# A change to a kernel

A Trainium2 kernel in raw Bass. Each change is traced through the code before it is run; then its result is given, and at the end why.

## The inputs

From the reference program:

~~~python
kernel_name = 'mk_recurrent_d1_jaxref_r2_12dc44'
~~~

The reference program's inputs, by name, type and shape:

~~~text
L0_attn_x: float32 [4, 1024, 1024]
L0_attn_qkv_w: float32 [3072, 1024]
L0_attn_qkv_norm_w: float32 [1024]
L0_attn_proj_w: float32 [1024, 1024]
L0_attn_proj_norm_w: float32 [1024]
L0_attn_norm_w: float32 [1024]
L0_attn_s: float32 [16]
L0_ffn_weight: float32 [1024, 1024]
L0_ffn_bias: float32 [1024]
~~~

## The kernel

This version passes the check below. Parts that the changes do not touch are left out, as marked.

~~~python
from contextlib import ExitStack
import concourse.bass as bass
from concourse import mybir
ALU = mybir.AluOpType
ACT = mybir.ActivationFunctionType
AX_X = mybir.AxisListType.X
F32 = mybir.dt.float32
F32R = mybir.dt.float32r
F16 = mybir.dt.float16
F8 = mybir.dt.float8e4
P = 128
BANK = 512
T = 128
CHUNKS = 2
BT = CHUNKS * T
LN_EPS = 1e-5
NORM_EPS = 1e-6
F32_EPS = 2.0 ** -23
QKV_CLIP = 1e-5
FFN_EPS = 1e-10
MAGIC = 1.5 * 2.0 ** 23
Y_SCALE = 2.0 ** 10
class Stage:
    def __init__(self, nc, ctx, name, step=1):
        self.sem, self.step, self.count = ctx.enter_context(nc.semaphore(name)), step, 0
    def mark(self, instruction):
        instruction.then_inc(self.sem, self.step)
        self.count += self.step
        return self, self.count
class Waits:
    def __init__(self):
        self.seen = {}
    def __call__(self, name, engine, *marks):
        for mark in marks:
            if mark is None:
                continue
            stage, value = mark
            if self.seen.get((name, id(stage)), 0) < value:
                engine.wait_ge(stage.sem, value)
                self.seen[(name, id(stage))] = value
def program(nc, x, qkv_w, qkv_norm_w, proj_w, proj_norm_w, norm_w, decay, ffn_w, ffn_b, out):
    batch, seq, C = x.shape
    H = decay.shape[0]
    D = C // H
    NCB = C // P
    HALF = C // BANK
    CPH = NCB // HALF
    NB = batch * seq // BT
    NCHUNK = seq // T
    assert 2 * D == P and T == P and C == HALF * BANK and seq % BT == 0
    PR = NCB
    x_rows = x.rearrange("b n c -> (b n) c")
    out_rows = out.rearrange("b n c -> (b n) c")
    with ExitStack() as ctx:
        def sb(name, shape, dt=F32):
            return ctx.enter_context(nc.sbuf_tensor(name, shape, dt))
        def ps(name, shape):
            return ctx.enter_context(nc.psum_tensor(name, shape, F32))
        def stage(name, step=1):
            return Stage(nc, ctx, name, step)
        wait_for = Waits()
        def pe_wait(*m): wait_for("pe", nc.tensor, *m)
        def dve_wait(*m): wait_for("dve", nc.vector, *m)
        def act_wait(*m): wait_for("act", nc.scalar, *m)
        def pool_wait(*m): wait_for("pool", nc.gpsimd, *m)
        def sync_wait(*m): wait_for("sync", nc.sync, *m)
        pe, dve, act, pool, sync = nc.tensor, nc.vector, nc.scalar, nc.gpsimd, nc.sync
        last_on_pool = [None]
        def on_pool(stage, issue):
            pool_wait(last_on_pool[0])
            last_on_pool[0] = stage.mark(issue())
            return last_on_pool[0]
# ... lines 73 to 75 left out
        xt = sb("xt", [P, 2, CHUNKS, C])
        y = sb("y", [P, C])
        a_hi = sb("a_hi", [P, NCB, BT], F16)
        a_lo = sb("a_lo", [P, NCB, BT], F16)
        b_hi = sb("b_hi", [P, NCB, BT], F16)
        b_lo = sb("b_lo", [P, NCB, BT], F16)
        b_full = sb("b_full", [P, 2, CPH, P])
        gate = sb("gate", [P, CHUNKS, C])
        Q_OFF, K_OFF = 0, PR * BT * 2
        V_OFF = K_OFF + PR * BT
        O_OFF = V_OFF + CHUNKS * C
        QL_OFF = O_OFF
        ST_OFF = QL_OFF + 2 * C
        SM_OFF = ST_OFF + 2 * PR * P
        NSC = C // (2 * T)
        SQ_OFF = SM_OFF + NSC * 2 * T
        RAW = (SQ_OFF + 2 * BANK) // C
        arena = sb("arena", [P, RAW * C])
        o_hi = sb("o_hi", [P, CHUNKS, PR, T], F32R)
        o_lo = sb("o_lo", [P, CHUNKS, PR, T], F32R)
# ... lines 96 to 102 left out
        sq = arena[:, SQ_OFF:RAW * C].rearrange("p (k r t) -> p k r t", k=2, r=CPH)
        raw = arena[:, :].rearrange("p (n c) -> p n c", c=C)
        sq_sum = sb("sq_sum", [P, 2, HALF, 2, T])
# ... lines 106 to 108 left out
        ident = sb("ident", [P, P])
# ... lines 110 to 113 left out
        cols = sb("cols", [P, 3, NCB])
# ... lines 115 to 124 left out
        NG = 3
        ring = ps("ring", [P, NG, BANK])
# ... lines 127 to 129 left out
        ring_free = [()] * NG
        ring_at = [0]
        def ring_bank():
            b = ring_at[0] % NG
            ring_at[0] += 1
            pe_wait(*ring_free[b])
            return b
        const_dma = [stage(f"const_dma{i}", 16) for i in range(7)]
# ... lines 138 to 146 left out
        dve_const = stage("dve_const")
# ... lines 148 to 169 left out
        neg_s = dve_const.mark(dve.tensor_scalar(s_pair[:, :], s_pair[:, :], -1.0, None, ALU.mult))
        act_wait(d_pos, neg_s, t_iota, e_iota)
        for h in range(H):
            mask_exp = act_const.mark(act.activation(mask[:, h, :], diff, ACT.Exp, scale=s_tok[:, h:h + 1]))
# ... lines 174 to 195 left out
        cols_ready = dve_const.mark(dve.tensor_tensor(cols[:, 1, :], cols[:, 1, :], cols[:, 1, :], ALU.mult))
        def over_tokens(col, n):
            return col.unsqueeze(2).to_broadcast([P, col.shape[1], n])
        w_dma = [stage(f"w_dma{i}", 16) for i in range(RAW)]
# ... lines 200 to 210 left out
        def load_more():
            while rows_to_load and not held[rows_to_load[0][3]]:
                key, w, tile, slot = rows_to_load.pop(0)
                held[slot], slot_of[key] = True, slot
                sync_wait(raw_free[slot])
                loaded_mark[slot] = w_dma[slot].mark(sync.dma_start(raw[:, slot, :], w[tile * P:(tile + 1) * P, :]))
        def release(slot, mark):
            raw_free[slot], held[slot] = mark, False
            load_more()
        w_abs_act = stage("w_abs_act")
        junk_mark = [None]
        def sum_rows(key, col):
            slot = slot_of[key]
            if col % 2:
                act_wait(loaded_mark[slot], junk_mark[0])
                mark = junk_mark[0] = w_abs_act.mark(act.activation(
                    o_ps[:, :, :, :].rearrange("p k r t -> p (k r t)"), raw[:, slot, :], ACT.Abs,
                    accum_out=wsum[:, col:col + 1]))
            else:
                dve_wait(loaded_mark[slot])
                mark = w_abs.mark(dve.tensor_reduce(wsum[:, col:col + 1], raw[:, slot, :], AX_X, ALU.add,
                                                    apply_absolute_value=True))
            if key[0] == "qkv_sum":
                release(slot, mark)
        def matrix_mean(which, first, n, clip):
            dve_wait((w_abs, w_abs.count), (w_abs_act, w_abs_act.count))
            tot = w_total.mark(dve.tensor_reduce(wtot[:, which:which + 1], wsum[:, first:first + n], AX_X, ALU.add))
            b = ring_bank()
            pe_wait(tot, mean_all)
            summed = w_sum_ps.mark(pe.matmul(ring[:, b, 0:1], mean_sq[:, :], wtot[:, which:which + 1],
                                             start=True, stop=True))
            dve_wait(summed)
            scale, inv = wscale[:, 2 * which:2 * which + 1], wscale[:, 2 * which + 1:2 * which + 2]
            mark = w_total.mark(dve.tensor_scalar(scale, ring[:, b, 0:1], 1.0 / (n * P), clip, ALU.mult, ALU.max))
            ring_free[b] = (mark,)
            dve_wait(mark)
            mark = w_total.mark(dve.tensor_scalar(inv, scale, FFN_EPS if which == 0 else 0.0, None, ALU.add))
            dve_wait(mark)
            return w_total.mark(dve.reciprocal(inv, inv))
        turn = [0]
        w_round_pool = stage("w_round_pool")
        def round_rows(key, which, scaled):
            slot, inv = slot_of[key], wscale[:, 2 * which + 1:2 * which + 2]
            if slot % 2:
                pool_wait(scaled, loaded_mark[slot])
                rounded = on_pool(w_round_pool, lambda: pool.tensor_scalar(raw[:, slot, :], raw[:, slot, :], inv, MAGIC,
                                                                           ALU.mult, ALU.add))
            else:
                act_wait(scaled, loaded_mark[slot])
                rounded = w_round.mark(act.activation(raw[:, slot, :], raw[:, slot, :], ACT.Copy, scale=inv, bias=MAGIC))
            dve_wait(rounded)
            return w_clip.mark(dve.tensor_scalar(raw[:, slot, :], raw[:, slot, :], MAGIC - 1.0, MAGIC + 1.0,
                                                 ALU.max, ALU.min))
        def turn_rows(key, clipped, dest, tile):
            slot = slot_of[key]
            fits = None if dest is proj_q else False
            pe_wait(clipped, ident_ready)
            marks = []
            for half in range(HALF):
                b = ring_bank()
                for j in range(CPH):
                    cb = half * CPH + j
                    ins = pe.transpose(ring[:, b, j * P:(j + 1) * P], raw[:, slot, cb * P:(cb + 1) * P], ident[:, :])
                turned = w_turned.mark(ins)
                to = dest[:, half * CPH:(half + 1) * CPH, tile * P:(tile + 1) * P]
                bank = ring[:, b, :].rearrange("p (j t) -> p j t", j=CPH)
                turn[0] += 1
                if turn[0] % 2:
                    act_wait(turned)
                    mark = w_out_act.mark(act.activation(to, bank, ACT.Copy, bias=-MAGIC, saturate=fits))
                else:
                    dve_wait(turned)
                    mark = w_out_dve.mark(dve.tensor_scalar(to, bank, -MAGIC, None, ALU.add, saturate=fits))
                ring_free[b] = (mark,)
                marks.append(mark)
            release(slot, turned)
            return marks
        AHEAD = 2
        def quantise(name, tiles, which, scaled, dest, after=lambda n, ready: None):
            clipped, ready = {}, {}
            for n in range(len(tiles) + AHEAD):
                if n < len(tiles):
                    clipped[n] = round_rows((name, tiles[n]), which, scaled)
                if n >= AHEAD:
                    t = tiles[n - AHEAD]
                    ready[t] = turn_rows((name, t), clipped[n - AHEAD], dest, t)
                    after(n - AHEAD, ready)
            return tuple(ready[tiles[-1]])
        mean_all = dve_const.mark(dve.memset(mean_sq[:, :], 1.0 / C))
        x_dma = [[stage(f"x_dma{s}{c}", 16) for c in range(CHUNKS)] for s in range(2)]
        out_dma = [[stage(f"out_dma{s}{c}", 16) for c in range(CHUNKS)] for s in range(2)]
        x_loaded, stored = {}, {}
        def load_x(i):
            for c in range(CHUNKS):
                row = (i * CHUNKS + c) * T
                sync_wait(stored.get((i - 2, c)))
                x_loaded[i, c] = x_dma[i % 2][c].mark(sync.dma_start(xt[:, i % 2, c, :], x_rows[row:row + T, :]))
        load_x(0)
        QKV_TILES = 3 * NCB
        rows_to_load += [(("ffn", t), ffn_w, t, t) for t in range(NCB)]
        rows_to_load += [(("proj", t), proj_w, t, (NCB + t) % RAW) for t in range(NCB)]
        summed_first = list(range(RAW, QKV_TILES))
        rows_to_load += [(("qkv_sum", t), qkv_w, t, (2 * NCB + n) % RAW) for n, t in enumerate(summed_first)]
        kept = [*range(RAW - 2, RAW), *range(RAW - 2)]
        rows_to_load += [(("qkv", t), qkv_w, t, t) for t in kept]
        FREE_FROM = 3 * PR * BT // C + 0
        rows_to_load += [(("qkv", t), qkv_w, t, FREE_FROM + (t - RAW) % (RAW - FREE_FROM)) for t in summed_first]
        load_more()
        load_x(1)
        st_ln = stage("ln_small")
        st_lnp = stage("ln_pool")
        st_y = stage("y_done")
        st_yt = stage("y_turned")
        st_ahi = stage("a_hi_done")
        st_alo = stage("a_lo_done")
        st_bf = stage("b_full_done")
        st_bhi = stage("b_hi_done")
        st_blo = stage("b_lo_done")
        st_ffn = stage("ffn_ps")
        st_z = stage("z_done")
        st_gate = stage("gate_done")
        st_qk = stage("qk_ps")
        st_q = stage("q_done")
        st_k = stage("k_done")
        st_v_ps = stage("v_ps")
        st_v = stage("v_done")
        st_ql = stage("q_decay_done")
# ... lines 338 to 345 left out
        st_sq = stage("sq_done")
        st_on = stage("sq_weighted")
        st_red = stage("sq_summed")
        st_ohi = stage("o_hi_done")
        st_olo = stage("o_lo_done")
        st_ss = stage("sq_total_ps")
        st_gs = stage("gamma_small")
        st_gp = stage("gamma_pool")
        st_pr = stage("proj_ps")
        st_m = stage("gated")
        st_add = stage("out_done")
        done = {}
        def norm_stats(i, c):
            k = ln[:, (i % 2) * CHUNKS + c, :]
            src = xt[:, i % 2, c, :]
            dve_wait(x_loaded[i, c], done.get(("y", i - 2, c)), done.get(("z", i - 2, c)))
            for half in range(HALF):
                m = st_ln.mark(dve.bn_stats(k[:, 6 * half:6 * half + 6], src[:, half * BANK:(half + 1) * BANK]))
            dve_wait(m)
            m = st_ln.mark(dve.bn_aggr(k[:, 12:14], k[:, 0:12]))
            dve_wait(m)
            var, a, b = k[:, 13:14], k[:, 14:15], k[:, 15:17]
            m = st_ln.mark(dve.tensor_scalar(a, var, LN_EPS, None, ALU.add))
            dve_wait(m)
            m = st_ln.mark(dve.scalar_tensor_tensor(out=b, in0=a.to_broadcast([P, 2]), scalar=F32_EPS,
                                                    in1=var.to_broadcast([P, 2]), op0=ALU.mult, op1=ALU.add))
            pool_wait(m, halves_ready, ffn_scaled)
            m = on_pool(st_lnp, lambda: pool.tensor_tensor(k[:, 17:20], k[:, 14:17], halves[:, 0:3], ALU.pow))
            pool_wait(m)
            rho = on_pool(st_lnp, lambda: pool.tensor_scalar(k[:, 20:21], k[:, 18:19], Y_SCALE, None, ALU.mult))
            m = on_pool(st_lnp, lambda: pool.tensor_tensor(k[:, 21:22], k[:, 17:18], k[:, 19:20], ALU.mult))
            pool_wait(m)
            beta = on_pool(st_lnp, lambda: pool.tensor_tensor(k[:, 22:23], k[:, 21:22], wscale[:, 6:7], ALU.mult))
            done["rho", i, c], done["beta", i, c] = rho, beta
        def normalise(i, c):
            k = ln[:, (i % 2) * CHUNKS + c, :]
            dve_wait(done["rho", i, c], done.get("y_read"))
            done["y", i, c] = st_y.mark(dve.tensor_scalar(y[:, :], xt[:, i % 2, c, :], k[:, 12:13], k[:, 20:21],
                                                          ALU.subtract, ALU.mult))
        def turn_y(i, c):
            pe_wait(done["y", i, c], ident_ready)
            ts = slice(c * T, (c + 1) * T)
            for half in range(HALF):
                b = ring_bank()
                for j in range(CPH):
                    cb = half * CPH + j
                    ins = pe.transpose(ring[:, b, j * P:(j + 1) * P], y[:, cb * P:(cb + 1) * P], ident[:, :])
                turned = st_yt.mark(ins)
                done["y_read"] = turned
                bank = ring[:, b, :].rearrange("p (j t) -> p j t", j=CPH)
                hs = slice(half * CPH, (half + 1) * CPH)
                act_wait(turned, done.get(("ffn", i - 1, c)))
                hi = st_ahi.mark(act.activation(a_hi[:, hs, ts], bank, ACT.Copy))
                dve_wait(hi, cols_ready)
                st_alo.mark(dve.tensor_tensor(a_lo[:, hs, ts], bank, a_hi[:, hs, ts], ALU.subtract))
                full = b_full[:, half, :, :]
                dve_wait(done.get(("b_lo", half)))
                wide = st_bf.mark(dve.tensor_tensor(full, bank, over_tokens(cols[:, 0, hs], T), ALU.mult))
                ring_free[b] = (wide,)
                act_wait(wide, done.get(("v_ps", i - 1, c)))
                bhi = st_bhi.mark(act.activation(b_hi[:, hs, ts], full, ACT.Copy))
                dve_wait(bhi)
                done["b_lo", half] = st_blo.mark(dve.tensor_tensor(b_lo[:, hs, ts], full, b_hi[:, hs, ts], ALU.subtract))
            done["a", i, c] = (st_alo, st_alo.count)
            done["b", i, c] = (st_blo, st_blo.count)
        def ffn(i, c, half):
            ts = slice(c * T, (c + 1) * T)
            cs = slice(half * BANK, (half + 1) * BANK)
            pe_wait(done["a", i, c], *ffn_weights)
            b = ring_bank()
            for cb in range(NCB):
                for part in (a_hi, a_lo):
                    ins = pe.matmul(ring[:, b, :], part[:, cb, ts], ffn_q[:, cb, cs],
                                    start=(cb == 0 and part is a_hi), stop=(cb == NCB - 1 and part is a_lo))
            summed = st_ffn.mark(ins)
            done["ffn", i, c] = summed
            dve_wait(summed, done["beta", i, c], c_bias, done.get(("out", i - 1, c)))
            z = st_z.mark(dve.scalar_tensor_tensor(
                out=gate[:, c, cs], in0=ring[:, b, :], scalar=ln[:, (i % 2) * CHUNKS + c, 22:23],
                in1=bias[:, cs], op0=ALU.mult, op1=ALU.add))
            done["z", i, c] = z
            ring_free[b] = (z,)
            act_wait(z)
            done["gate", i, c, half] = st_gate.mark(act.activation(gate[:, c, cs], gate[:, c, cs], ACT.Silu))
        def project_qk(i, j):
            pe_wait(*(done["b", i, c] for c in range(CHUNKS)), *qkv_ready[2 * j], *qkv_ready[2 * j + 1])
            b = ring_bank()
            for e in range(2):
                o = (2 * j + e) * P
                for cb in range(NCB):
                    for part in (b_hi, b_lo):
                        ins = pe.matmul(ring[:, b, e * BT:(e + 1) * BT], qkv_q[:, cb, o:o + P], part[:, cb, :],
                                        start=(cb == 0 and part is b_hi), stop=(cb == NCB - 1 and part is b_lo))
            summed = st_qk.mark(ins)
            act_wait(summed, alpha_ready)
            if 2 * j < PR:
                act_wait(done.get(("scores", i - 1, CHUNKS - 1)), done.get(("q_decay", i - 1, CHUNKS - 1, HALF - 1)),
                         raw_free[j])
                for e in range(2):
                    rows = slice(e * D, (e + 1) * D)
                    bank = ring[rows, b, :].rearrange("p (r c t) -> p r c t", r=2, c=CHUNKS)
                    m = st_q.mark(act.activation(q_diag[rows, 2 * j:2 * j + 2, :, e * T:(e + 1) * T], bank, ACT.Copy,
                                                 scale=wscale[rows, 7:8]))
                done["q", i, 2 * j // CPH] = m
            else:
                r = 2 * j - PR
                act_wait(done.get(("scores", i - 1, CHUNKS - 1)), done.get(("k_turned", i - 1)),
                         raw_free[(K_OFF + r * BT) // C])
                bank = ring[:, b, :].rearrange("p (r t) -> p r t", r=2)
                m = st_k.mark(act.activation(k_t[:, r:r + 2, :], bank, ACT.Copy, scale=wscale[:, 7:8]))
                done["k", i] = m
            ring_free[b] = (m,)
        def project_v(i, c, half):
            per_half = BANK // P
            first_tile = 2 * NCB + half * per_half
            ts = slice(c * T, (c + 1) * T)
            pe_wait(*(m for t in range(first_tile, first_tile + per_half) for m in qkv_ready[t]))
            b = ring_bank()
            cs = slice(half * BANK, (half + 1) * BANK)
            for cb in range(NCB):
                for part in (b_hi, b_lo):
                    ins = pe.matmul(ring[:, b, :], part[:, cb, ts],
                                    qkv_q[:, cb, 2 * C + half * BANK:2 * C + (half + 1) * BANK],
                                    start=(cb == 0 and part is b_hi), stop=(cb == NCB - 1 and part is b_lo))
            summed = st_v_ps.mark(ins)
            act_wait(summed, alpha_ready, done.get(("o", i - 1, c, HALF - 1)), raw_free[V_OFF // C + c])
            m = st_v.mark(act.activation(v_tok[:, c, cs], ring[:, b, :], ACT.Copy, scale=wscale[:, 7:8]))
            ring_free[b] = (m,)
            done["v", i, c] = m
            done["v_ps", i, c] = summed
        def decay_q(i, c, half):
            if (i * CHUNKS + c) % NCHUNK == 0:
                done["q_decay", i, c, half] = done.get("q_decay_last")
                return
            hs = slice(half * CPH, (half + 1) * CPH)
            pool_wait(done["q", i, half], tables_ready, done.get(("q_decay_read", half)))
            for e in range(2):
                rows = slice(e * D, (e + 1) * D)
                m = on_pool(st_ql, lambda: pool.tensor_tensor(q_decay[rows, hs, :], q_diag[rows, hs, c, e * T:(e + 1) * T],
                                                  lam_q[rows, hs, :], ALU.mult))
            done["q_decay", i, c, half] = done["q_decay_last"] = m
        at = {"score": 0, "o": 0, "state": 0}
        def attention(i, c, beside):
# ... lines 489 to 493 left out
            def scores(r):
                k = at["score"]
                at["score"] += 1
                pe_wait(done["k", i], done["q", i, 0], done["q", i, 1], done.get(("score_free", k % 2)))
                summed = st_sc.mark(pe.matmul(score_ps[:, k % 2, 0:2 * T], k_t[:, r, ts], q_diag[:, r, c, :],
                                              start=True, stop=True))
                done["scores", i, c] = summed
                dve_wait(summed, mask_ready, done.get(("masked_read", k % NSC)))
                m = st_scm.mark(dve.tensor_tensor(scores_m[:, k % NSC, :].rearrange("p (e t) -> p e t", e=2),
                                                  score_ps[:, k % 2, 0:2 * T].rearrange("p (e t) -> p e t", e=2),
                                                  mask[:, 2 * r:2 * r + 2, :], ALU.mult))
                done["score_free", k % 2] = m
                masked[r] = (k % NSC, m)
            def turn_k():
                for half in range(HALF):
                    b = ring_bank()
                    for j in range(CPH):
                        ins = pe.transpose(ring[:, b, j * P:(j + 1) * P], k_t[:, half * CPH + j, ts], ident[:, :])
                    turned = st_kt.mark(ins)
                    heads = 2 * CPH
                    dve_wait(turned, tables_ready, done.get("kv"))
                    m = st_kl.mark(dve.tensor_tensor(
                        k_decay[:, half * BANK:(half + 1) * BANK].rearrange("p (h d) -> p h d", d=D),
                        ring[:, b, :].rearrange("p (h d) -> p h d", d=D),
                        lam_k[:, half * heads:(half + 1) * heads].unsqueeze(2).to_broadcast([P, heads, D]), ALU.mult))
                    ring_free[b] = (m,)
                    done["k_decay"] = m
                done["k_turned", i] = turned
            def update_state():
                pe_wait(done["k_decay"], done["v", i, c], done.get("kv_free"))
                for r in range(PR):
                    for e in range(2):
                        hs = slice(r * P + e * D, r * P + (e + 1) * D)
                        ins = pe.matmul(kv_ps[e * D:(e + 1) * D, r, :], k_decay[:, hs], v_tok[:, c, hs],
                                        start=True, stop=True)
                done["kv"] = st_kv.mark(ins)
            def decay_state(cross_before):
                if first:
                    return [None, None]
                marks = []
                for e in range(2):
                    rows, cs = slice(e * D, (e + 1) * D), slice(e * D, (e + 1) * D)
                    pool_wait(done["state"], cross_before, tables_ready)
                    marks.append(on_pool(st_sd, lambda: pool.tensor_tensor(
                        state[rows, new, :, cs], state[rows, old, :, cs],
                        lam_T[rows, :].unsqueeze(2).to_broadcast([D, PR, D]), ALU.mult)))
                return marks
            def add_state(decayed, cross_before):
                for e in range(2):
                    rows, cs = slice(e * D, (e + 1) * D), slice(e * D, (e + 1) * D)
                    to = state[rows, new, :, cs]
                    if first:
                        dve_wait(done["kv"], state_zero, cross_before)
                        m = st_s.mark(dve.tensor_copy(to, kv_ps[rows, :, :]))
                    else:
                        dve_wait(done["kv"], decayed[e])
                        m = st_s.mark(dve.tensor_tensor(to, to, kv_ps[rows, :, :], ALU.add))
                done["state_next"] = done["kv_free"] = m
            def outputs(r):
                k = at["o"]
                half, slot = r // CPH, r % CPH
                if slot == 0:
                    pe_wait(*done.get(("o_free", k % 2), ()))
                if not first:
                    pe_wait(done["q_decay", i, c, half], done["state"])
                    done["cross"] = st_o.mark(pe.matmul(o_ps[:, k % 2, slot, :], state[:, old, r, :],
                                                        q_decay[:, r, :], start=True, stop=False,
                                                        skip_group_check=True))
                    done["q_decay_read", half] = done["cross"]
                buf, m = masked[r]
                pe_wait(m, done["v", i, c])
                for e in range(2):
                    ins = pe.matmul(o_ps[e * D:(e + 1) * D, k % 2, slot, :],
                                    v_tok[:, c, r * P + e * D:r * P + (e + 1) * D],
                                    scores_m[:, buf, e * T:(e + 1) * T], start=first, stop=True,
                                    skip_group_check=True)
                summed = st_o.mark(ins)
                done["masked_read", buf] = summed
                if slot < CPH - 1:
                    return
                done["o", i, c, half] = summed
                at["o"] += 1
                hs = slice(half * CPH, (half + 1) * CPH)
                o = o_ps[:, k % 2, :, :]
                act_wait(summed, done.get("sq_read"))
                squared = st_sq.mark(act.activation(sq[:, 0, :, :], o, ACT.Square, scale=float(D) ** -0.5))
                act_wait(done.get(("proj", i - 1, c)), cols_ready)
                for j in range(CPH):
                    hi = st_ohi.mark(act.activation(o_hi[:, c, half * CPH + j, :], o[:, j, :], ACT.Copy,
                                                    scale=cols[:, 2, half * CPH + j:half * CPH + j + 1]))
                dve_wait(hi, squared)
                for j in range(CPH):
                    r2 = half * CPH + j
                    lo = st_olo.mark(dve.scalar_tensor_tensor(
                        out=o_lo[:, c, r2, :], in0=o[:, j, :], scalar=cols[:, 2, r2:r2 + 1],
                        in1=o_hi[:, c, r2, :].bitcast(F32), op0=ALU.mult, op1=ALU.subtract))
                done["o_free", k % 2] = (lo,)
                done["o_lo_c", i, c] = lo
                dve_wait(done.get("sq_read"))
                weighted = st_on.mark(dve.tensor_tensor(sq[:, 1, :, :], sq[:, 0, :, :], over_tokens(cols[:, 1, hs], T),
                                                        ALU.mult))
                dve_wait(weighted, done.get(("sq_total", c)))
                for kind in range(2):
                    done["sq_read"] = st_red.mark(dve.tensor_reduce(
                        sq_sum[:, c, half, kind, :], sq[:, kind, :, :].rearrange("p r t -> p t r"), AX_X, ALU.add))
                done["red_c", i, c] = done["sq_read"]
            cross_before = done.get("cross")
            scores(0)
            scores(1)
            if not last:
                decayed = decay_state(cross_before)
                turn_k()
            for r in range(PR):
                if r % 2 == 0 and beside:
                    beside.pop(0)()
                if r == 2 and not last:
                    update_state()
                if r == 5 and not last:
                    add_state(decayed, cross_before)
                outputs(r)
                if r + 2 < PR:
                    scores(r + 2)
                if c + 1 < CHUNKS and r % CPH == CPH - 1:
                    decay_q(i, c + 1, r // CPH)
            if not last:
                done["state"] = done["state_next"]
                at["state"] += 1
        def output_scale(i, c):
            b = ring_bank()
            pe_wait(done["red_c", i, c], ones_ready)
            for kind in range(2):
                for half in range(HALF):
                    ins = pe.matmul(ring[:, b, kind:kind + 1], sq_sum[:, c, half, kind, :], mean_w[:, :],
                                    start=(half == 0), stop=(half == HALF - 1))
            done["sq_total", c] = summed = st_ss.mark(ins)
            k = og[:, c, :]
            dve_wait(summed, done.get(("out_half", c)))
            m = st_gs.mark(dve.tensor_scalar(k[:, 0:1], ring[:, b, 0:1], NORM_EPS, None, ALU.add))
            dve_wait(m)
            m = st_gs.mark(dve.scalar_tensor_tensor(out=k[:, 1:2], in0=k[:, 0:1], scalar=F32_EPS,
                                                    in1=ring[:, b, 1:2], op0=ALU.mult, op1=ALU.add))
            ring_free[b] = (m,)
            pool_wait(m, halves_ready, proj_scaled)
            m = on_pool(st_gp, lambda: pool.tensor_tensor(k[:, 2:3], k[:, 1:2], halves[:, 3:4], ALU.pow))
            pool_wait(m)
            done["gamma", i, c] = on_pool(st_gp, lambda: pool.tensor_tensor(k[:, 3:4], k[:, 2:3], wscale[:, 4:5], ALU.mult))
        def project_out(i, c, half):
            if half == 0:
                output_scale(i, c)
            k = og[:, c, :]
            cs = slice(half * BANK, (half + 1) * BANK)
            pe_wait(done["o_lo_c", i, c], *proj_weights)
            b = ring_bank()
            for cb in range(NCB):
                for part in (o_hi, o_lo):
                    ins = pe.matmul(ring[:, b, :], part[:, c, cb, :], proj_q[:, cb, cs],
                                    start=(cb == 0 and part is o_hi), stop=(cb == NCB - 1 and part is o_lo))
            summed = st_pr.mark(ins)
            done["proj", i, c] = summed
            dve_wait(summed, done["gamma", i, c], done["gate", i, c, half])
            m = st_m.mark(dve.scalar_tensor_tensor(out=gate[:, c, cs], in0=ring[:, b, :], scalar=k[:, 3:4],
                                                   in1=gate[:, c, cs], op0=ALU.mult, op1=ALU.mult))
            ring_free[b] = (m,)
            done["out_half", c] = m
            pool_wait(m)
            o = xt[:, i % 2, c, cs]
            done["out", i, c] = on_pool(st_add, lambda: pool.tensor_tensor(o, o, gate[:, c, cs], ALU.add))
            if half < HALF - 1:
                return
            sync_wait(done["out", i, c])
            row = (i * CHUNKS + c) * T
            stored[i, c] = out_dma[i % 2][c].mark(sync.dma_start(out_rows[row:row + T, :], xt[:, i % 2, c, :]))
            if c == CHUNKS - 1 and i + 2 < NB:
                load_x(i + 2)
        for t in range(NCB):
            sum_rows(("ffn", t), t)
        inv_ffn = matrix_mean(0, 0, NCB, 0.0)
        dve_wait(inv_ffn)
        ffn_scaled = w_total.mark(dve.tensor_scalar(wscale[:, 6:7], wscale[:, 0:1], 1.0 / Y_SCALE, None, ALU.mult))
        ffn_weights = quantise("ffn", range(NCB), 0, inv_ffn, ffn_q)
        for c in range(CHUNKS):
            norm_stats(0, c)
        normalise(0, 0)
        for t in range(NCB):
            sum_rows(("proj", t), NCB + t)
        inv_proj = proj_scaled = matrix_mean(2, NCB, NCB, QKV_CLIP)
        dve_wait(tables_ready)
        turn_y(0, 0)
        normalise(0, 1)
        def sum_beside(n, ready):
            sum_rows(("qkv_sum", summed_first[n]), 2 * NCB + n)
        proj_weights = quantise("proj", range(NCB), 2, inv_proj, proj_q, sum_beside)
        turn_y(0, 1)
        for n in range(NCB, len(summed_first)):
            sum_rows(("qkv_sum", summed_first[n]), 2 * NCB + n)
        for c in range(CHUNKS):
            for half in range(HALF):
                ffn(0, c, half)
        for n, t in enumerate(kept):
            sum_rows(("qkv", t), 2 * NCB + len(summed_first) + n)
        done["o_free", 0] = done["o_free", 1] = (junk_mark[0],)
        inv_qkv = matrix_mean(1, 2 * NCB, QKV_TILES, QKV_CLIP)
        dve_wait(inv_qkv)
        m = w_total.mark(dve.tensor_tensor(wscale[:, 8:9], wscale[:, 2:3], peak[:, 2:3], ALU.mult))
        dve_wait(m)
        alpha_ready = w_total.mark(dve.tensor_scalar(wscale[:, 7:8], wscale[:, 8:9], 1.0 / Y_SCALE, None, ALU.mult))
        qkv_ready = {}
        BEHIND = 2
        def project_beside(n, ready):
            qkv_ready.update(ready)
            if n % 2 and BEHIND <= n < 2 * NCB + BEHIND:
                project_qk(0, (n - 1 - BEHIND) // 2)
        quantise("qkv", range(QKV_TILES), 1, inv_qkv, qkv_q, project_beside)
        for half in range(HALF):
            project_v(0, 0, half)
        dve_wait((w_turned, w_turned.count))
        state_zero = dve_const.mark(dve.memset(state, 0.0))
        for e in range(2):
            rows = slice(e * D, (e + 1) * D)
            q_pad_ready = dve_const.mark(dve.memset(q_diag[rows, :, :, (1 - e) * T:(2 - e) * T], 0.0))
        pe_wait(q_pad_ready)
        def beside(step, i, c):
            return [lambda h=half: step(i, c, h) for half in range(HALF)]
        for i in range(NB):
            more = i + 1 < NB
            if i > 0:
                for j in range(PR):
                    project_qk(i, j)
            for half in range(HALF):
                decay_q(i, 0, half)
            if i > 0:
                for half in range(HALF):
                    project_v(i, 0, half)
            if more:
                for c in range(CHUNKS):
                    norm_stats(i + 1, c)
                normalise(i + 1, 0)
            attention(i, 0, (beside(ffn, i, 0) if i > 0 else []) + beside(project_v, i, 1))
            if more:
                turn_y(i + 1, 0)
                normalise(i + 1, 1)
            attention(i, 1, (beside(ffn, i, 1) if i > 0 else []) + beside(project_out, i, 0))
            if more:
                turn_y(i + 1, 1)
            for half in range(HALF):
                project_out(i, 1, half)
        for i in (NB - 2, NB - 1):
            for c in range(CHUNKS):
                sync_wait(stored[i, c])
_INS = ["L0_attn_x", "L0_attn_qkv_w", "L0_attn_qkv_norm_w", "L0_attn_proj_w", "L0_attn_proj_norm_w",
        "L0_attn_norm_w", "L0_attn_s", "L0_ffn_weight", "L0_ffn_bias"]
def kernel(**inputs):
    import numpy as np
    import concourse.bacc as bacc
    from concourse.bass_utils import run_bass_kernel_spmd
    nc = bacc.Bacc("TRN2", target_bir_lowering=False, num_devices=1)
    arrays, args = {}, []
    for name in _INS:
        a = np.ascontiguousarray(inputs[name])
        arrays[f"in_{name}"] = a
        args.append(nc.dram_tensor(f"in_{name}", a.shape, mybir.dt.from_np(a.dtype), kind="ExternalInput").ap())
    shape = arrays["in_L0_attn_x"].shape
    args.append(nc.dram_tensor("out_0", shape, F32, kind="ExternalOutput").ap())
    program(nc, *args)
    result = run_bass_kernel_spmd(nc, [arrays], core_ids=[0])
    return result.results[0]["out_0"]
~~~

## The check

Each version is built for the chip and then run in the instruction-level simulator with its race detector on. The run must end, and the outputs must be finite and agree with the reference within bounds. A version can fail by a data race, a semaphore race, a deadlock, NaN or inf, wrong values, a read of memory that it has not written, or a refusal by the build. The simulator fills memory that was never written with NaN and refuses most reads of bytes that still belong to an earlier tile. The race detector takes semaphore waits and drains, with what follows from them, as order. Queue order serves between TensorE's matmuls and transposes, except in the row-tile case below; on another engine it does not order a compute instruction's write after an earlier compute instruction's read, whatever the distance. It also counts as data races, when nothing orders them, two engines on one PSUM bank and 32-partition quadrant, reads included; two matmuls from different row tiles of one tiling mode into one bank and quadrant; and two Pool instructions in which different Q7 cores both read or both write the same 16 partitions, the cores being counted from each operand's start partition. A wait on an engine's compute instruction covers its earlier compute instructions. Most reads of SBUF or PSUM bytes last written under another tensor's name are refused, padding included.

## Change 1, to the kernel above

~~~diff
--- before.py
+++ after.py
@@ -300,12 +300,12 @@
         x_dma = [[stage(f"x_dma{s}{c}", 16) for c in range(CHUNKS)] for s in range(2)]
         out_dma = [[stage(f"out_dma{s}{c}", 16) for c in range(CHUNKS)] for s in range(2)]
         x_loaded, stored = {}, {}
-        def load_x(i):
-            for c in range(CHUNKS):
-                row = (i * CHUNKS + c) * T
-                sync_wait(stored.get((i - 2, c)))
-                x_loaded[i, c] = x_dma[i % 2][c].mark(sync.dma_start(xt[:, i % 2, c, :], x_rows[row:row + T, :]))
-        load_x(0)
+        def load_x(i, c):
+            row = (i * CHUNKS + c) * T
+            sync_wait(stored.get((i - 2, c)))
+            x_loaded[i, c] = x_dma[i % 2][c].mark(sync.dma_start(xt[:, i % 2, c, :], x_rows[row:row + T, :]))
+        for c in range(CHUNKS):
+            load_x(0, c)
         QKV_TILES = 3 * NCB
         rows_to_load += [(("ffn", t), ffn_w, t, t) for t in range(NCB)]
         rows_to_load += [(("proj", t), proj_w, t, (NCB + t) % RAW) for t in range(NCB)]
@@ -313,10 +313,11 @@
         rows_to_load += [(("qkv_sum", t), qkv_w, t, (2 * NCB + n) % RAW) for n, t in enumerate(summed_first)]
         kept = [*range(RAW - 2, RAW), *range(RAW - 2)]
         rows_to_load += [(("qkv", t), qkv_w, t, t) for t in kept]
-        FREE_FROM = 3 * PR * BT // C + 0
+        FREE_FROM = 3 * PR * BT // C
         rows_to_load += [(("qkv", t), qkv_w, t, FREE_FROM + (t - RAW) % (RAW - FREE_FROM)) for t in summed_first]
         load_more()
-        load_x(1)
+        for c in range(CHUNKS):
+            load_x(1, c)
         st_ln = stage("ln_small")
         st_lnp = stage("ln_pool")
         st_y = stage("y_done")
@@ -355,6 +356,10 @@
         st_m = stage("gated")
         st_add = stage("out_done")
         done = {}
+        put_off = []
+        def catch_up(left=0):
+            while len(put_off) > left:
+                put_off.pop(0)()
         def norm_stats(i, c):
             k = ln[:, (i % 2) * CHUNKS + c, :]
             src = xt[:, i % 2, c, :]
@@ -382,32 +387,33 @@
             dve_wait(done["rho", i, c], done.get("y_read"))
             done["y", i, c] = st_y.mark(dve.tensor_scalar(y[:, :], xt[:, i % 2, c, :], k[:, 12:13], k[:, 20:21],
                                                           ALU.subtract, ALU.mult))
-        def turn_y(i, c):
+        def turn_y(i, c, half):
             pe_wait(done["y", i, c], ident_ready)
             ts = slice(c * T, (c + 1) * T)
-            for half in range(HALF):
-                b = ring_bank()
-                for j in range(CPH):
-                    cb = half * CPH + j
-                    ins = pe.transpose(ring[:, b, j * P:(j + 1) * P], y[:, cb * P:(cb + 1) * P], ident[:, :])
-                turned = st_yt.mark(ins)
-                done["y_read"] = turned
-                bank = ring[:, b, :].rearrange("p (j t) -> p j t", j=CPH)
-                hs = slice(half * CPH, (half + 1) * CPH)
-                act_wait(turned, done.get(("ffn", i - 1, c)))
-                hi = st_ahi.mark(act.activation(a_hi[:, hs, ts], bank, ACT.Copy))
-                dve_wait(hi, cols_ready)
-                st_alo.mark(dve.tensor_tensor(a_lo[:, hs, ts], bank, a_hi[:, hs, ts], ALU.subtract))
-                full = b_full[:, half, :, :]
-                dve_wait(done.get(("b_lo", half)))
-                wide = st_bf.mark(dve.tensor_tensor(full, bank, over_tokens(cols[:, 0, hs], T), ALU.mult))
-                ring_free[b] = (wide,)
-                act_wait(wide, done.get(("v_ps", i - 1, c)))
-                bhi = st_bhi.mark(act.activation(b_hi[:, hs, ts], full, ACT.Copy))
-                dve_wait(bhi)
-                done["b_lo", half] = st_blo.mark(dve.tensor_tensor(b_lo[:, hs, ts], full, b_hi[:, hs, ts], ALU.subtract))
-            done["a", i, c] = (st_alo, st_alo.count)
-            done["b", i, c] = (st_blo, st_blo.count)
+            hs = slice(half * CPH, (half + 1) * CPH)
+            b = ring_bank()
+            for j in range(CPH):
+                cb = half * CPH + j
+                ins = pe.transpose(ring[:, b, j * P:(j + 1) * P], y[:, cb * P:(cb + 1) * P], ident[:, :])
+            turned = st_yt.mark(ins)
+            done["y_read"] = turned
+            bank = ring[:, b, :].rearrange("p (j t) -> p j t", j=CPH)
+            full = b_full[:, half, :, :]
+            dve_wait(turned, cols_ready, done.get(("b_lo", half)))
+            wide = st_bf.mark(dve.tensor_tensor(full, bank, over_tokens(cols[:, 0, hs], T), ALU.mult))
+            act_wait(turned, done.get(("ffn", i - 1, c)))
+            a_done = st_ahi.mark(act.activation(a_hi[:, hs, ts], bank, ACT.Copy))
+            dve_wait(a_done)
+            m = st_alo.mark(dve.tensor_tensor(a_lo[:, hs, ts], bank, a_hi[:, hs, ts], ALU.subtract))
+            ring_free[b] = (m, wide)
+            done["a", i, c] = m
+            act_wait(wide, done.get(("v_ps", i - 1, c)))
+            b_done = st_bhi.mark(act.activation(b_hi[:, hs, ts], full, ACT.Copy))
+            def rest():
+                dve_wait(b_done)
+                done["b", i, c] = done["b_lo", half] = st_blo.mark(
+                    dve.tensor_tensor(b_lo[:, hs, ts], full, b_hi[:, hs, ts], ALU.subtract))
+            put_off.append(rest)
         def ffn(i, c, half):
             ts = slice(c * T, (c + 1) * T)
             cs = slice(half * BANK, (half + 1) * BANK)
@@ -581,22 +587,25 @@
                 for j in range(CPH):
                     hi = st_ohi.mark(act.activation(o_hi[:, c, half * CPH + j, :], o[:, j, :], ACT.Copy,
                                                     scale=cols[:, 2, half * CPH + j:half * CPH + j + 1]))
-                dve_wait(hi, squared)
-                for j in range(CPH):
-                    r2 = half * CPH + j
-                    lo = st_olo.mark(dve.scalar_tensor_tensor(
-                        out=o_lo[:, c, r2, :], in0=o[:, j, :], scalar=cols[:, 2, r2:r2 + 1],
-                        in1=o_hi[:, c, r2, :].bitcast(F32), op0=ALU.mult, op1=ALU.subtract))
-                done["o_free", k % 2] = (lo,)
-                done["o_lo_c", i, c] = lo
-                dve_wait(done.get("sq_read"))
-                weighted = st_on.mark(dve.tensor_tensor(sq[:, 1, :, :], sq[:, 0, :, :], over_tokens(cols[:, 1, hs], T),
-                                                        ALU.mult))
-                dve_wait(weighted, done.get(("sq_total", c)))
-                for kind in range(2):
-                    done["sq_read"] = st_red.mark(dve.tensor_reduce(
-                        sq_sum[:, c, half, kind, :], sq[:, kind, :, :].rearrange("p r t -> p t r"), AX_X, ALU.add))
-                done["red_c", i, c] = done["sq_read"]
+                def split():
+                    dve_wait(hi)
+                    for j in range(CPH):
+                        r2 = half * CPH + j
+                        lo = st_olo.mark(dve.scalar_tensor_tensor(
+                            out=o_lo[:, c, r2, :], in0=o[:, j, :], scalar=cols[:, 2, r2:r2 + 1],
+                            in1=o_hi[:, c, r2, :].bitcast(F32), op0=ALU.mult, op1=ALU.subtract))
+                    done["o_free", k % 2] = (lo, squared)
+                    done["o_lo_c", i, c] = lo
+                def sum_squares():
+                    dve_wait(squared, done.get("sq_read"))
+                    weighted = st_on.mark(dve.tensor_tensor(sq[:, 1, :, :], sq[:, 0, :, :],
+                                                            over_tokens(cols[:, 1, hs], T), ALU.mult))
+                    dve_wait(weighted, done.get(("sq_total", c)))
+                    for kind in range(2):
+                        done["sq_read"] = st_red.mark(dve.tensor_reduce(
+                            sq_sum[:, c, half, kind, :], sq[:, kind, :, :].rearrange("p r t -> p t r"), AX_X, ALU.add))
+                    done["red_c", i, c] = done["sq_read"]
+                put_off.extend((split, sum_squares))
             cross_before = done.get("cross")
             scores(0)
             scores(1)
@@ -604,8 +613,8 @@
                 decayed = decay_state(cross_before)
                 turn_k()
             for r in range(PR):
-                if r % 2 == 0 and beside:
-                    beside.pop(0)()
+                for step in beside.get(r, ()):
+                    step()
                 if r == 2 and not last:
                     update_state()
                 if r == 5 and not last:
@@ -613,6 +622,8 @@
                 outputs(r)
                 if r + 2 < PR:
                     scores(r + 2)
+                if put_off:
+                    put_off.pop(0)()
                 if c + 1 < CHUNKS and r % CPH == CPH - 1:
                     decay_q(i, c + 1, r // CPH)
             if not last:
@@ -638,8 +649,6 @@
             pool_wait(m)
             done["gamma", i, c] = on_pool(st_gp, lambda: pool.tensor_tensor(k[:, 3:4], k[:, 2:3], wscale[:, 4:5], ALU.mult))
         def project_out(i, c, half):
-            if half == 0:
-                output_scale(i, c)
             k = og[:, c, :]
             cs = slice(half * BANK, (half + 1) * BANK)
             pe_wait(done["o_lo_c", i, c], *proj_weights)
@@ -663,8 +672,8 @@
             sync_wait(done["out", i, c])
             row = (i * CHUNKS + c) * T
             stored[i, c] = out_dma[i % 2][c].mark(sync.dma_start(out_rows[row:row + T, :], xt[:, i % 2, c, :]))
-            if c == CHUNKS - 1 and i + 2 < NB:
-                load_x(i + 2)
+            if i + 2 < NB:
+                load_x(i + 2, c)
         for t in range(NCB):
             sum_rows(("ffn", t), t)
         inv_ffn = matrix_mean(0, 0, NCB, 0.0)
@@ -678,12 +687,16 @@
             sum_rows(("proj", t), NCB + t)
         inv_proj = proj_scaled = matrix_mean(2, NCB, NCB, QKV_CLIP)
         dve_wait(tables_ready)
-        turn_y(0, 0)
+        for half in range(HALF):
+            turn_y(0, 0, half)
+        catch_up()
         normalise(0, 1)
         def sum_beside(n, ready):
             sum_rows(("qkv_sum", summed_first[n]), 2 * NCB + n)
         proj_weights = quantise("proj", range(NCB), 2, inv_proj, proj_q, sum_beside)
-        turn_y(0, 1)
+        for half in range(HALF):
+            turn_y(0, 1, half)
+        catch_up()
         for n in range(NCB, len(summed_first)):
             sum_rows(("qkv_sum", summed_first[n]), 2 * NCB + n)
         for c in range(CHUNKS):
@@ -712,31 +725,46 @@
             rows = slice(e * D, (e + 1) * D)
             q_pad_ready = dve_const.mark(dve.memset(q_diag[rows, :, :, (1 - e) * T:(2 - e) * T], 0.0))
         pe_wait(q_pad_ready)
-        def beside(step, i, c):
-            return [lambda h=half: step(i, c, h) for half in range(HALF)]
         for i in range(NB):
             more = i + 1 < NB
-            if i > 0:
-                for j in range(PR):
+            for j in range(PR):
+                if i > 0:
                     project_qk(i, j)
-            for half in range(HALF):
-                decay_q(i, 0, half)
+                    catch_up(max(0, 1 - j))
+                    if j == 1:
+                        output_scale(i - 1, 1)
+                    if j in (2, 4):
+                        project_out(i - 1, 1, j // 2 - 1)
+                if j in (PR // 2, PR // 2 + 1):
+                    decay_q(i, 0, j - PR // 2)
+            if more:
+                norm_stats(i + 1, 0)
+                normalise(i + 1, 0)
             if i > 0:
                 for half in range(HALF):
                     project_v(i, 0, half)
+            during = [{r: [] for r in range(PR)} for c in range(CHUNKS)]
+            for half in range(HALF):
+                if i > 0:
+                    for c in range(CHUNKS):
+                        during[c][2 * half].append(lambda c=c, h=half: ffn(i, c, h))
+                during[0][4 + 2 * half].append(lambda h=half: project_v(i, 1, h))
+                during[1][4 + 2 * half].append(lambda h=half: project_out(i, 0, h))
+            during[1][3].append(lambda: output_scale(i, 0))
             if more:
-                for c in range(CHUNKS):
-                    norm_stats(i + 1, c)
-                normalise(i + 1, 0)
-            attention(i, 0, (beside(ffn, i, 0) if i > 0 else []) + beside(project_v, i, 1))
-            if more:
-                turn_y(i + 1, 0)
-                normalise(i + 1, 1)
-            attention(i, 1, (beside(ffn, i, 1) if i > 0 else []) + beside(project_out, i, 0))
-            if more:
-                turn_y(i + 1, 1)
-            for half in range(HALF):
-                project_out(i, 1, half)
+                during[0][1].append(lambda: norm_stats(i + 1, 1))
+                during[0][5].append(lambda: turn_y(i + 1, 0, 0))
+                during[0][7].append(lambda: turn_y(i + 1, 0, 1))
+                during[1][1].append(lambda: normalise(i + 1, 1))
+                during[1][3].append(lambda: turn_y(i + 1, 1, 0))
+                during[1][5].append(lambda: turn_y(i + 1, 1, 1))
+            for c in range(CHUNKS):
+                attention(i, c, during[c])
+            catch_up(HALF)
+        catch_up()
+        output_scale(NB - 1, 1)
+        for half in range(HALF):
+            project_out(NB - 1, 1, half)
         for i in (NB - 2, NB - 1):
             for c in range(CHUNKS):
                 sync_wait(stored[i, c])
~~~

### Trace

1. The diff, hunk by hunk.
- `load_x` takes one chunk: `xt[:, i % 2, c, :]`, `x_dma`, `stored`.
- `FREE_FROM` loses `+ 0`; `load_x(1, c)` is called in a loop.
- `put_off` and `catch_up` are new Python lists of deferred steps.
- `turn_y` works on one half. `wide` moves ahead of the `a_hi` copy, `ring_free[b] = (m, wide)`, and the `b_lo` subtract is deferred. It touches `ring` bank b, `b_full`, `a_hi`, `a_lo`, `b_hi`, `b_lo`, `st_yt`, `st_bf`, `st_ahi`.
- `outputs` defers `split` and `sum_squares`: `o_ps`, `o_lo`, `sq`, `sq_sum`, `done["o_free", k % 2]`.
- `beside` becomes a dict by `r`; one deferred step runs per `r`.
- `output_scale` leaves `project_out`; `load_x(i + 2, c)` follows each store.
- The prologue calls `turn_y` per half, then `catch_up()`.
- The main loop is rearranged: `project_out(i - 1, 1, ·)` moves into the `project_qk` loop, and `turn_y`, `norm_stats`, `normalise` move into `during`.

2. Sizes. `bn_aggr(k[:, 12:14], k[:, 0:12])` consumes two groups of 6 columns, so HALF = 2, C = 1024, NCB = PR = 8, CPH = 4. One ring bank is 512 fp32 columns over all 128 partitions, that is all four quadrants.

3. The old `turn_y` had three readers of `bank`. ScalarE read first after `act_wait(turned, ...)`. VectorE then stood behind `dve_wait(hi, cols_ready)`, which covered both the `a_lo` subtract and `wide`. That wait kept the two engines apart on the bank.

4. The new `turn_y`, first call `turn_y(0, 0, 0)`, with `turned` = (`st_yt`, 1). VectorE runs `dve_wait(turned, cols_ready, done.get(("b_lo", half)))`, the last being None, then `wide = ... dve.tensor_tensor(full, bank, ...)`, which reads `ring[:, b, :]`. ScalarE runs `act_wait(turned, done.get(("ffn", i - 1, c)))`, the second being None for i = 0, then `act.activation(a_hi[:, hs, ts], bank, ACT.Copy)`, which reads the same bank. Both are released by `st_yt >= 1`.

5. Does anything order these two reads? `act_wait(wide, ...)` stands after the `a_hi` copy and guards only the `b_hi` copy. `dve_wait(a_done)` stands after `wide` and guards only the `a_lo` subtract. Earlier waits of ScalarE concern VectorE instructions issued before `wide`, so they cannot cover it. Through TensorE there is no chain either: `turned` precedes both reads. Earlier VectorE waits on ScalarE likewise name instructions before this copy. So ScalarE and VectorE read one bank, in the same quadrants, unordered. The Trainium skill, page "PSUM — Partial Sum Buffer", states that two engines on the same bank and quadrant at once raise a collision error, a ScalarE read against a VectorE read included, and that colliding readers mostly get wrong data. The check counts this pair as a data race, reads included.

6. The same pair recurs at `turn_y(0, 0, 1)` with `st_yt` = 2. There ScalarE has waited for the `wide` of half 0 (`st_bf` = 1), not of half 1 (`st_bf` = 2). In the loop calls the extra mark `("ffn", i - 1, c)` is a TensorE mark and adds no order between the two readers.

7. Can the build stop earlier on a missing key? The deferred queue for i = 0, c = 0, popped once per `r`: `outputs(3)` appends split0, sum0, and r = 3 pops split0; r = 4 pops sum0; r = 5 appends and pops `rest` of half 0; r = 6 finds it empty; r = 7 appends `rest` of half 1, then split1, sum1, and pops `rest`. Two steps carry over. For c = 1: r = 0 pops split1, r = 1 pops sum1, so `done["red_c", i, 0]` is the half 1 mark before `output_scale(i, 0)` at r = 3. At r = 3 the queue becomes rest, split, sum; r = 3, 4 pop rest and split; r = 5 appends rest and pops sum; r = 6 pops rest; r = 7 appends two and pops split. One step, sum1, is left, and `catch_up(HALF)` does nothing. In the next block `catch_up(max(0, 1 - j))` leaves it at j = 0 and runs it at j = 1, just before `output_scale(i - 1, 1)`. `done["b", i + 1, c]` holds the half 1 mark for both chunks before `project_qk(i + 1, 0)`. `done["q", i, 1]` is set at j = 3, before `decay_q(i, 0, 1)` at j = 5. Every key exists when read.

8. `o_ps` reuse. The bank of `outputs(3)` for c = 1 (k odd at slot 0 of r = 4 next, k even at r = 0) needs the newest `o_free`. For c = 0: bank 0 is filled at r = 0..3 and split at r = 3; bank 1 is filled at r = 4..7 and split at r = 0 of c = 1, before r = 4 refills it under `pe_wait(*done.get(("o_free", k % 2), ()))`. For c = 1 bank 0 is split at r = 4 and bank 1 at r = 7. `split` waits for `hi`, which covers the earlier Square on ScalarE, so the two engines stay apart here.

9. `sq`. The Square of the next half waits for `done.get("sq_read")`; sum0 is emitted at r = 4 or 5, before `outputs(7)`, and sum1 at r = 1 or at j = 1, before the next `outputs(3)`. Each mark is current when it is needed.

10. `y`. `normalise(i + 1, 1)` at r = 1 of c = 1 waits for `y_read`, last set by `turn_y(i + 1, 0, 1)` at r = 7 of c = 0. `normalise(i + 1, 0)` follows `turn_y(i, 1, 1)` the same way. Both overwrite after the transposes.

11. `a_hi` for chunk 1 is overwritten at r = 3 of c = 1, after `ffn(i, 1, 1)` at r = 2, whose mark `act_wait` names. `b_hi` for chunk 0 waits for `("v_ps", i, 0)`, a TensorE mark that covers the earlier `project_qk` reads; for chunk 1, `project_v(i, 1, 1)` was emitted at r = 6 of c = 0.

12. `xt`. `load_x(i + 1, 1)` is now emitted at j = 4 of block i, behind `sync_wait(stored.get((i - 1, 1)))`, and `norm_stats(i + 1, 1)` at r = 1 of c = 0 waits for `x_loaded`. `gate[:, 1]` is rewritten by `ffn(i, 1, ·)` after `done.get(("out", i - 1, 1))`, set at j = 4. The lines that define `first`, `last`, `old`, `new` and the PSUM tensors other than `ring` are left out.

13. Weighing. Steps 7 to 12 show no missing key and no stale mark, and no buffer grows. Step 5 shows an unordered pair of reads of one ring bank by VectorE and ScalarE. No semaphore chain joins them on any schedule, and it is met in the prologue at `turn_y(0, 0, 0)`, before any of the rearranged loop runs. The forecast is a PSUM bank conflict reported as a data race.

Verdict before the run: it fails with a data race (chance of passing: 3 in 100).

### Result

The version failed with a data race.

~~~text
PsumBankConflict: PSUM bank conflict (core 0): DVE READ(ring) and the earlier Activation READ(ring) both use PSUM bank 0, partitions 0-31, and nothing orders them: the earlier instruction is Activation instruction #54 and engine DVE is only synchronized with Activation instructions through #53.
Prior Instruction I-434 : ACT Activation wait:S[y_turned]>=1 out=[dt.float16@a_hi_set:[[2048, 128], [256, 4], [1, 128]]] in=[dt.float32@ring_set:[[1536, 128], [1, 512]], 0, 1, 0] func=ActivationFunctionType.Copy  update:S[a_hi_done]++1
Current Instruction I-432 : DVE TensorTensor wait:S[dve_const]>=13 out=[dt.float32@b_full_set:[[1024, 128], [1, 512]]] in=[dt.float32@ring_set:[[1536, 128], [1, 512]], dt.float32@cols_set:[[24, 128], [1, 4], [0, 128]]] op=AluOpType.mult  update:S[b_full_done]++1
~~~

## Trying a fix

Step 5 found it: Activation #54 (I-434) is the `a_hi` copy behind `y_turned` >= 1, and DVE's I-432 is `wide`, which knows Activation only through #53. A repair must order the two `ring` reads; the copy waiting for `wide` does, at every `turn_y` call.

~~~diff
--- before.py
+++ after.py
@@ -402,5 +402,5 @@
             dve_wait(turned, cols_ready, done.get(("b_lo", half)))
             wide = st_bf.mark(dve.tensor_tensor(full, bank, over_tokens(cols[:, 0, hs], T), ALU.mult))
-            act_wait(turned, done.get(("ffn", i - 1, c)))
+            act_wait(turned, wide, done.get(("ffn", i - 1, c)))
             a_done = st_ahi.mark(act.activation(a_hi[:, hs, ts], bank, ACT.Copy))
             dve_wait(a_done)
~~~

ScalarE now reads the bank only after `wide`, and the `a_lo` subtract still waits for `a_done`, so the three reads form one chain and `ring_free` covers its end. `wide` is issued earlier and waits for nothing that follows the copy, so no cycle arises. What remains is a second fault in the rearranged loop or in left-out lines; steps 7 to 12 and a recount of `put_off` show none. Chance of passing: 88 in 100.

The patched version passed the check.

The run confirms that waiting for `wide` removes the conflict, and that no second fault shows behind it; the patched version was not run on a chip. The patch cures the fault. It gives up only the overlap of the `a_hi` copy with the `b_full` multiply, which was the fault itself, and keeps the new order and the deferred steps. In `ring_free[b] = (m, wide)` the mark `wide` adds nothing, since `m` follows it on VectorE.

## Why change 1 failed

The message and the check give the rule: two engines on one PSUM bank and quadrant need an order, reads included. In the original kernel `dve_wait(hi, cols_ready)` put both VectorE reads behind the copy.

A chip would be harmed when the reads overlap (not run): the Trainium skill, page "PSUM — Partial Sum Buffer", states that a ScalarE read against a VectorE read raises a collision error and mostly returns wrong data.

The trace in hindsight. Steps 4 and 5 decided it: same pair, same first call. Step 1 overstates one move: only the chunk 1 calls of `norm_stats` and `normalise` go into `during`; the chunk 0 calls stay outside, now ahead of `project_v`. It also calls `catch_up` a list; only `put_off` is one, and `catch_up` is the function that runs its steps. The queue count of step 7 recounts correctly for a block with `more` set. Steps 8 and 9 leave out the last block, which has no `turn_y`: there the steps run earlier (sum1 of c = 0 at r = 0 of c = 1) and the final `catch_up()` runs the last sum1, so their conclusions stand. Steps 7 to 12 named no second fault, and the patched version passed with that schedule unchanged. Step 2 inferred HALF = 2; `cols_set` row 24 = 3 × 8 gives NCB = 8, so C = 1024 = 2 × 512, which agrees.

To carry over. When readers of a PSUM bank are reordered in raw Bass, list for each reader the waits that stand before it. Waiting for the same TensorE mark does not by itself order two engines against each other, and two reads of one bank and quadrant can collide as well.
